# Transformer layer with rotary grouped-query attention and a ternary feed-forward

A Trainium2 kernel in Tile, and a series of changes to it. Each change is traced through the code, then its result is given.

The kernel handles the sequence in units of 512 tokens: it normalises them, projects and rotates queries and keys, attends, and finishes each unit with a tail of output projection, ternary feed-forward and normalisation. Attention is a stream of exponentials, 32 per group (four heads, or in the last unit one token tile of all heads) and 128 per unit. `window` issues up to four of them on PE and Activation, runs the maxima of later groups ahead on PE and DVE, and trails with `av_piece`. Projection and tail parts are queued by step number in `todo`, collected into `ready`, and admitted to PSUM banks by `do_parts`. Most units pass through DRAM tiles: `q_to_dram` and `stack_queries` for queries, `av_out` into `d_av` and `fetch` for the attention result. PE, DVE and Activation run in the written order in the main loop, while Tile orders Pool and the DMAs by dependencies and slots.

## The inputs

The reference program's inputs, by name, type and shape:

~~~text
L0_attn_x: float32 [8, 1024, 256]
L0_attn_Wq: float32 [256, 256]
L0_attn_Wk: float32 [256, 64]
L0_attn_Wv: float32 [256, 64]
L0_attn_Wo: float32 [256, 256]
L0_ffn_weight: float32 [256, 256]
L0_ffn_alpha: float32 [1]
L0_ffn_bias: float32 [256]
~~~

## The kernel

This version passes the check below. Parts that the changes do not touch are left out, as marked.

~~~python
from contextlib import ExitStack
import concourse.bass as bass
import concourse.tile as tile
from concourse import mybir
from concourse.masks import make_identity
from concourse._compat import with_exitstack
F32 = mybir.dt.float32
F32R = mybir.dt.float32r
AF = mybir.ActivationFunctionType
ALU = mybir.AluOpType
AX = mybir.AxisListType
PSUM = bass.MemoryType.PSUM
DRAM = bass.MemoryType.DRAM
P = 128
H = 16
HKV = 4
G = H // HKV
HD = 16
UT = 4
UQ = UT * P
EPS = 1e-5
THRESH_FACTOR = 0.7
@with_exitstack
def kernel_body(
    ctx: ExitStack,
    tc: tile.TileContext,
    x: bass.AP,
# ... lines 28 to 34 left out
    cos_q: bass.AP,
    sin_q: bass.AP,
    cos_k: bass.AP,
    sin_k: bass.AP,
    cos_kt: bass.AP,
    sin_kt: bass.AP,
    out: bass.AP,
):
    nc = tc.nc
    B, S, D = x.shape
    DK = HKV * HD
    ROT = D + DK
    QKV = ROT + DK
    ND = D // P
    NK = S // P
    UPB = S // UQ
    NU = B * UPB
    NROW = 3 * HD
    SPU = G * NK
    NSTEP = NU * SPU
    LEAD, START = 13, 10
    const = ctx.enter_context(tc.tile_pool(name="const", bufs=1))
    xp = ctx.enter_context(tc.tile_pool(name="xp", bufs=2))
    small = ctx.enter_context(tc.tile_pool(name="small", bufs=4))
    work = ctx.enter_context(tc.tile_pool(name="work", bufs=2))
    qkp = ctx.enter_context(tc.tile_pool(name="qkp", bufs=1))
    ep = ctx.enter_context(tc.tile_pool(name="ep", bufs=13))
    avp = ctx.enter_context(tc.tile_pool(name="avp", bufs=5))
    tailp = ctx.enter_context(tc.tile_pool(name="tailp", bufs=1))
    dram = ctx.enter_context(tc.tile_pool(name="dram", bufs=3, space=DRAM))
    ps_mx = ctx.enter_context(tc.tile_pool(name="ps_mx", bufs=3, space=PSUM))
    ps_e = ctx.enter_context(tc.tile_pool(name="ps_e", bufs=4, space=PSUM))
    ps_av = ctx.enter_context(tc.tile_pool(name="ps_av", bufs=1, space=PSUM))
    def load_x(u, tag, bufs):
        b, half = divmod(u, UPB)
        t = xp.tile([P, UT, D], F32, tag=tag, name=f"{tag}_{u}", bufs=bufs)
        src = x[b, half * UQ : (half + 1) * UQ, :].rearrange("(t p) d -> p t d", p=P)
        for ts in (slice(0, 2), slice(2, 4)) if u == 0 else (slice(0, 4),):
            nc.sync.dma_start(out=t[:, ts, :], in_=src[:, ts, :])
        return t
    x_sb = {0: load_x(0, "x", 2)}
    ident = const.tile([P, P], F32, name="ident")
    make_identity(nc, ident)
    mhalf = const.tile([P, 2], F32, name="mhalf")
    nc.gpsimd.memset(mhalf, -0.5)
    fill = const.tile([32, 2, P], F32, name="fill")
    for i, value in enumerate((0.0, -1.0)):
        nc.gpsimd.memset(fill[:, i, :], value)
    ident_r = const.tile([P, P], F32R, name="ident_r")
    nc.scalar.copy(ident_r, ident)
    wqkv = tailp.tile([P, ND, QKV], F32, tag="hl0", name="wqkv")
    for src, lo, n in ((w_q, 0, D), (w_k, D, DK), (w_v, ROT, DK)):
        nc.sync.dma_start(
            out=wqkv[:, :, lo : lo + n], in_=src.rearrange("(c p) n -> p c n", p=P)
        )
    cos_q_sb, sin_q_sb = (const.tile([P, S], F32, name=f"{n}_q_sb") for n in ("cos", "sin"))
    cos_k_sb = const.tile([P, NK, DK // 2], F32, name="cos_k_sb")
    sin_k_sb = const.tile([P, NK, DK], F32, name="sin_k_sb")
    nc.sync.dma_start(out=cos_k_sb, in_=cos_k)
    nc.sync.dma_start(out=sin_k_sb, in_=sin_k)
    fill_d = dram.tile([2, 32 * P], F32, tag="fill", name="fill_d", bufs=1)
# ... lines 96 to 102 left out
    cos_kt_sb, sin_kt_sb = (const.tile([P, UPB, P], F32, name=f"{n}_kt_sb") for n in ("cos", "sin"))
    nc.sync.dma_start(out=cos_kt_sb, in_=cos_kt)
    nc.sync.dma_start(out=sin_kt_sb, in_=sin_kt)
    bias_bc = const.tile([P, D], F32, name="bias_bc")
    nc.sync.dma_start(out=bias_bc, in_=bias.partition_broadcast(P))
    alpha_bc = const.tile([P, 1], F32, name="alpha_bc")
    nc.sync.dma_start(out=alpha_bc, in_=alpha.partition_broadcast(P))
    k_st, v_aug, q_st = [], [], []
    for i in range(2):
        q_st.append(const.tile([P, G, 2, UQ], F32R, name=f"q_st{i}"))
    for i in range(3):
        k_st.append(const.tile([P, 2, S], F32R, name=f"k_st{i}"))
        v_aug.append(const.tile([P, NK, HKV, 32], F32, name=f"v_aug{i}"))
    def fill_rows(st, value, lo, n):
        flat = "p c t -> p (c t)" if len(st.shape) == 3 else "p j c t -> p (j c t)"
        for a in range(2):
            dst = st[64 * a + lo : 64 * a + lo + n].bitcast(F32).rearrange(flat)
            width = dst.shape[1]
            nc.sync.dma_start(
                out=dst, in_=fill_d[value : value + 1, 0:width].to_broadcast([n, width])
            )
    def fill_constant_parts(i):
        if i > 0:
            fill_rows(k_st[i], 1, NROW, 64 - NROW)
        nc.gpsimd.memset(v_aug[i], 1.0)
    def split_hi(eng, hi, src):
        if eng is nc.gpsimd:
            eng.tensor_scalar(hi, src, 1.0, 0.0, ALU.mult, ALU.add)
        else:
            nc.scalar.copy(hi, src)
    def split_lo(eng, lo, src, hi):
        eng.tensor_tensor(lo, src, hi.bitcast(F32), ALU.subtract)
    def split(eng, hi, lo, src, hi_eng=None):
        split_hi(hi_eng or eng, hi, src)
        split_lo(eng, lo, src, hi)
    def parts_of(w, name):
        return [const.tile(list(w.shape), F32R, name=name + l) for l in "hl"]
    def by_pairs(w):
        return w[:, :, :D].rearrange("p c (m e) -> p c e m", e=2)
    def by_place(w):
        return w[:, :, :D].rearrange("p c (e m) -> p c e m", e=2)
    spare = [1]
    def psum(shape, name, dtype=F32):
        if spare[0]:
            spare[0] += 1
            if spare[0] % 7 < 3:
                return ps_mx.tile(shape, dtype, tag="sm", name=name)
        return ps_e.tile(shape, dtype, tag="se", name=name)
    wt = const.tile([P, ND, D], F32R, name="wt")
    ffn = {}
    def measure():
        ffn["ones"] = work.tile([P, P], F32, tag="qt", name="ones", bufs=1)
        nc.gpsimd.memset(ffn["ones"], 1.0)
        ffn["w"] = tailp.tile([P, ND, D], F32, tag="a0", name="fw")
        nc.sync.dma_start(out=ffn["w"], in_=ffn_w.rearrange("(c p) d -> p c d", p=P))
    def add_up():
        part = ffn["part"] = small.tile([P, 1], F32, tag="part", name="part")
        nc.vector.tensor_reduce(part, ffn["w"], AX.XY, ALU.add, apply_absolute_value=True)
    def threshold():
        tot = psum([P, 1], "tot")
        nc.tensor.matmul(tot, ffn["ones"], ffn["part"], start=True, stop=True)
        delta = ffn["delta"] = small.tile([P, 2], F32, tag="delta", name="delta")
        for i, sign in enumerate((1.0, -1.0)):
            nc.scalar.mul(delta[:, i : i + 1], tot, sign / (D * D))
    def ternarize():
        fw, delta = ffn["w"], ffn["delta"]
        nc.gpsimd.tensor_scalar(delta, delta, THRESH_FACTOR, 0.0, ALU.mult, ALU.add)
        up = ffn["up"] = tailp.tile([P, ND, D], F32, tag="a1", name="up")
        down = tailp.tile([P, ND, D], F32, tag="x10", name="down")
        nc.gpsimd.tensor_scalar(up, fw, delta[:, 0:1], None, ALU.is_gt)
        nc.gpsimd.tensor_scalar(down, fw, delta[:, 1:2], None, ALU.is_lt)
        nc.gpsimd.tensor_tensor(up, up, down, ALU.subtract)
    def transpose_ternary():
        pt = psum([P, ND, D], "pt_w")
        for oc in range(ND):
            for dc in range(ND):
                nc.tensor.transpose(
                    pt[:, dc, oc * P : (oc + 1) * P], ffn["up"][:, oc, dc * P : (dc + 1) * P], ident
                )
        nc.scalar.copy(wt, pt)
    def ln_stats(src):
        n = src.shape[1]
        mv = small.tile([P, 2, 2], F32, tag="mv", name="mv")[:, :n]
        st = small.tile([P, 2, 6], F32, tag="bnst", name="bnst")
# ... lines 187 to 190 left out
        sc = small.tile([P, 2, 2], F32, tag="lnsc", name="lnsc")[:, :, :n]
# ... lines 192 to 210 left out
    def transposed(src, tag, name, copy=nc.scalar.copy):
# ... lines 212 to 217 left out
        dst = work.tile([P, ND, 2 * P], F32R, tag=tag, name=name, bufs=2 if tag[0] == "x" else 1)
        copy(dst, pt.bitcast(F32))
        return dst
    TERMS = ((0, 0), (0, 1), (1, 0))
    def chunk(part, c):
        return part[c] if isinstance(part, list) else part[:, c]
    def product(out, left, right, terms=TERMS):
        steps = [(i, j, c) for i, j in terms for c in range(ND)]
        for k, (i, j, c) in enumerate(steps):
            nc.tensor.matmul(
                out,
                chunk(left[i], c),
                chunk(right[j], c),
                start=(k == 0),
                stop=(k == len(steps) - 1),
            )
    def columns(parts, lo, n=P):
        return [part[:, :, lo : lo + n] for part in parts]
    def rotate(eng, x, cos, sin, t2):
        for dst, table in ((t2, sin), (x, cos)):
            eng.tensor_tensor(dst, x, table.unsqueeze(1).to_broadcast(list(x.shape)), ALU.mult)
        eng.tensor_tensor(x[:, 0], x[:, 0], t2[:, 1], ALU.subtract)
        eng.tensor_tensor(x[:, 1], x[:, 1], t2[:, 0], ALU.add)
    dq = {}
    class Project:
        def __init__(self, u, eng):
# ... lines 244 to 247 left out
            if u not in (1, 2):
                xn = qkp.tile([P, UT, D], F32, tag="xn", name=f"xn_{u}", bufs=2)
                xs = qkp.tile([P, 2, UT, D], F32R, tag="hl", name=f"xs_{u}")
                self.xn = [xn[:, 2 * p : 2 * p + 2, :] for p in range(2)]
                self.xs = [[xs[:, l, 2 * p : 2 * p + 2, :] for l in range(2)] for p in range(2)]
            else:
                self.xn = [
                    tailp.tile([P, 2, D], F32, tag=f"xn{p}", name=f"xn_{u}_{p}") for p in range(2)
                ]
                self.xs = [
                    [ep.tile([P, 2, D], F32R, tag="e", name=f"xs_{u}_{p}_{l}") for l in range(2)]
                    for p in range(2)
                ]
        def stats(self, p):
            self.sc[p] = ln_stats(x_sb[self.u][:, 2 * p : 2 * p + 2, :])
        def norm(self, p, eng=None):
            src = x_sb[self.u][:, 2 * p : 2 * p + 2, :]
            ln_apply(eng or self.eng, self.xn[p], src, self.sc[p])
        def hi(self, p, eng=None):
            split_hi(eng or self.eng, self.xs[p][0], self.xn[p])
        def lo(self, p, eng=None):
            split_lo(eng or self.eng, self.xs[p][1], self.xn[p], self.xs[p][0])
        def begin(self, p):
            self.stats(p)
            self.norm(p)
            self.hi(p)
            self.lo(p)
        def x(self, p, l):
            self.xt[p, l] = transposed(self.xs[p][l], f"xt{l}", f"xt{l}_{self.u}_{p}")
        def kv(self, p):
            if p == 0:
                self.pkv = psum([P, UQ], f"pkv_{self.u}")
            xt = [self.xt[p, l] for l in range(2)]
            product(self.pkv[:, self.tokens(p)], columns(wqkv_s, D, 2 * DK), xt)
            if p == 1:
                self.kv_t = qkp.tile([P, UQ], F32, tag="kv_t", name=f"kv_t_{self.u}")
                nc.scalar.copy(self.kv_t, self.pkv)
        def v(self):
# ... lines 286 to 290 left out
            if lo == 0:
                self.k_rot = qkp.tile([P, UT, DK], F32, tag="k_rot", name=f"k_rot_{self.u}")
# ... lines 293 to 299 left out
        def rotate_k(self):
            eng, ts = self.eng, slice(self.half * UT, (self.half + 1) * UT)
            rot = self.k_rot
            t2 = work.tile([P, UT, DK], F32, tag="t2k", name=f"t2k_{self.u}", bufs=1)
# ... lines 304 to 311 left out
        def split_k(self):
            self.k_parts = qkp.tile([P, UT, 2, DK], F32R, tag="k_parts", name=f"ks_{self.u}")
            hi, lo = (self.k_parts[:, :, l] for l in range(2))
            split(self.eng, hi, lo, self.k_rot, nc.scalar)
        def k(self):
# ... lines 317 to 323 left out
            self.hl["k"] = ep.tile([P, UQ], F32R, tag="e", name=f"hlk_{self.u}")
            nc.scalar.copy(self.hl["k"], pt.bitcast(F32))
        def kv_and_dram(self):
# ... lines 327 to 329 left out
            d_k = dram.tile([DK, UQ], F32, tag="d_k", name=f"d_k_{u}")
            nc.sync.dma_start(out=d_k, in_=self.kv_t[:DK])
            self.k_rot = qkp.tile([P, 2, P], F32, tag="k_rot", name=f"k_rot_{u}")
# ... lines 333 to 335 left out
        def kt(self):
            rotate(
                self.eng, self.k_rot, cos_kt_sb[:, self.half], sin_kt_sb[:, self.half],
                work.tile([P, 2, P], F32, tag="t2k", name=f"t2k_{self.u}", bufs=1),
            )
            hl = qkp.tile([P, 2, 2, P], F32R, tag="k_parts", name=f"ks_{self.u}")
            split(self.eng, hl[:, 0], hl[:, 1], self.k_rot)
            dk = self.dk = dram.tile([2, DK, UQ], F32, tag="dk", name=f"dk_{self.u}")
# ... lines 344 to 348 left out
        def q_product(self, p):
            if self.q_rot is None:
                self.q_rot = qkp.tile([P, 2, UQ], F32, tag="xn", name=f"q_rot_{self.u}", bufs=2)
            pq = psum([P, 2, 2 * P], f"pq_{self.u}_{p}")
            for e in range(2):
                product(pq[:, e], columns(wqkv_s, e * P), [self.xt[p, l] for l in range(2)])
            nc.scalar.copy(self.q_rot[:, :, self.tokens(p)], pq)
        def tokens(self, p):
            return slice(2 * p * P, 2 * (p + 1) * P)
        def rotate_q(self, p, eng=None):
            eng = eng or self.eng
            ts = slice(self.half * UQ + 2 * p * P, self.half * UQ + 2 * (p + 1) * P)
            rot = self.q_rot[:, :, self.tokens(p)]
            t2 = work.tile([P, 2, 2 * P], F32, tag="t2", name=f"t2_{self.u}_{p}", bufs=1)
            rotate(eng, rot, cos_q_sb[:, ts], sin_q_sb[:, ts], t2)
        def split_q(self, p, parts=(0, 1), eng=None, hi_eng=None):
            if "q" not in self.hl:
                self.hl["q"] = qkp.tile([P, 2, 2, UQ], F32R, tag="hl", name=f"hlq_{self.u}")
            eng, src = eng or self.eng, self.q_rot[:, :, self.tokens(p)]
            hi, lo = (self.hl["q"][:, l, :, self.tokens(p)] for l in range(2))
            if 0 in parts:
                split_hi(hi_eng or eng, hi, src)
            if 1 in parts:
                split_lo(eng, lo, src, hi)
        def q(self, p):
            self.q_product(p)
            self.rotate_q(p)
            self.split_q(p)
        def q_to_dram(self):
            dq[self.u] = dram.tile([2, D, UQ], F32, tag="dq", name=f"dq_{self.u}")
            rows = dq[self.u].rearrange("l (b c i e) t -> l c b i (e t)", c=2, e=2, i=HD // 2)
            for l in range(2):
                for c in range(2):
                    src = self.hl["q"][64 * c : 64 * (c + 1), l].rearrange("p e t -> p (e t)")
                    nc.sync.dma_start(out=rows[l, c], in_=src.bitcast(F32))
        def stack_keys(self):
            keys = slice(self.half * UQ, (self.half + 1) * UQ)
            src = self.dk.rearrange("l (r a d) t -> a l d r t", a=2, d=HD)
            for a in range(2):
                for band, l in enumerate((0, 0, 1)):
                    row = 64 * a + HD * band
                    nc.sync.dma_start(
                        out=k_st[self.b % 3][row : row + HD, :, keys].bitcast(F32), in_=src[a, l]
                    )
    def row_pickers():
# ... lines 394 to 396 left out
        selk = tailp.tile([P, 2, P], F32R, tag="hl1", name="selk")
        nc.vector.memset(selk.bitcast(F32), 0.0)
        half = small.tile([P, P // 2], F32, tag="half", name="half", bufs=1)
# ... lines 400 to 409 left out
        shift = const.tile([P, 1], F32, name="shift")
# ... lines 411 to 413 left out
        low = const.tile([8 * UT, 1], F32, name="low")
# ... lines 415 to 418 left out
    class PickRows:
        def __init__(self, sels):
            self.sel, self.selk, self.shift = sels[:3]
        def k(self, u, r):
            ps = psum([P, UQ], f"pk_{u}_{r}")
            nc.tensor.matmul(ps, self.selk[:, r], projects[u].hl["k"], start=True, stop=True)
            nc.scalar.activation(
                k_st[0][:, r, u * UQ : (u + 1) * UQ], ps, AF.Identity, bias=self.shift
            )
        def q(self, j, c, p=None):
# ... lines 429 to 431 left out
            for k, (l, e) in enumerate(((0, 0), (0, 1), (1, 0), (1, 1))):
                nc.tensor.matmul(
                    ps,
                    self.sel[rows, l, e, j, :],
                    projects[0].hl["q"][rows, l, e, tok],
                    start=(k == 0),
                    stop=(k == 3),
# ... lines 439 to 441 left out
    def stack_queries(u):
        for a in range(2):
            for band, l in enumerate((0, 1, 0)):
                row = 64 * a + HD * band
                nc.sync.dma_start(
                    out=q_st[u % 2][row : row + HD].bitcast(F32),
                    in_=dq[u][l].rearrange("(a j c d) t -> a d j c t", c=ND, a=2, j=G)[a],
                )
        fill_rows(q_st[u % 2], 0, NROW, 64 - NROW if u == 1 else 2)
    mx = {}
    def block_queries(i, r2=slice(None)):
        u, j = divmod(i, G)
        if u < NU - 1:
            return q_st[u % 2][:, j, r2, :]
        return q_st[u % 2][:, :, r2, j * P : (j + 1) * P]
    def head_and_tile(i, r2, t):
        return r2 * UT + t if i // G < NU - 1 else 2 * t + r2
    unmeasured, taken, mhl, shifts = [[], []], [0], {}, {}
    def max_half(a):
        if taken[0] % (4 * NK) == 0:
            i = taken[0] // (4 * NK)
            mx[i] = small.tile([P, 2, 2 * UT, 2], F32, tag="mx", name=f"mx_{i}")
            late = range(2) if i == 0 else (None,)
            order = [
                (i, t, r2, ch if first is None else first)
                for first in late for t in range(UT) for r2 in range(2)
                for ch in (range(2) if first is None else (first,))
            ]
            for queue in unmeasured:
                queue.extend(order)
        return a if unmeasured[a] else 1 - a
    def max_scores(a, pool=ps_mx, tag="sm"):
        i, t, r2, ch = unmeasured[a].pop(0)
        u = i // G
        queries = block_queries(i, r2)
        queries = queries[:, t * P : (t + 1) * P] if u < NU - 1 else queries[:, t]
        rows = slice(64 * a, 64 * a + 64)
        sm = pool.tile([P, 512], F32, tag=tag, name=f"sm_{i}_{a}_{t}_{r2}_{ch}")
        nc.tensor.matmul(
            sm,
            queries[rows],
            k_st[(u // UPB) % 3][rows, r2, ch * 512 : (ch + 1) * 512],
            start=True,
            stop=True,
        )
        x = head_and_tile(i, r2, t)
        nc.vector.tensor_reduce(mx[i][:, a, x, ch : ch + 1], sm, AX.X, ALU.max)
        taken[0] += 1
        if taken[0] % (4 * NK) == 0:
            shift_join(i)
            due.append((taken[0] + (4 if i < 3 else 6), i))
    def shift_join(i):
        m = mhl[i] = small.tile([P, 2, 2, 2 * UT], F32, tag="mc", name=f"mc_{i}")
        halves = mx.pop(i).unsqueeze(2).to_broadcast([P, 2, 2, 2 * UT, 2])
        nc.vector.tensor_reduce(m, halves, AX.X, ALU.max)
    def shift_rows(i):
        m = mhl.pop(i)
        pm = psum([8 * UT, P], f"pm_{i}")
        nc.tensor.transpose(pm, m.rearrange("p a l x -> p (a l x)"), ident)
        mh = work.tile([8 * UT, P], F32R, tag="mh", name=f"mh_{i}")
        nc.scalar.copy(mh, pm)
        mhl[i] = pm, mh
    def shift_low(i):
        pm, mh = mhl.pop(i)
        ml = work.tile([8 * UT, P], F32R, tag="ml", name=f"ml_{i}")
        nc.vector.scalar_tensor_tensor(ml, mh.bitcast(F32), sels[3], pm, ALU.mult, ALU.add)
        n = 4 * UT
        for a in range(2):
            row = 64 * a + NROW
            dst = block_queries(i)[row : row + 2].bitcast(F32)
            if len(dst.shape) == 4:
                dst = dst.rearrange("l j c t -> l (j c) t")
            shifts[i] = nc.sync.dma_start(out=dst, in_=ml[n * a : n * a + n, :].bitcast(F32)).ins
    es, av_ps, av_sb, d_av = {}, {}, {}, {}
    def exp_scores(n, r2, a, sc):
        i, kt = divmod(n, NK)
        queries = block_queries(i, r2)
        rows = slice(64 * a, 64 * a + 64)
        nc.tensor.matmul(
            sc if len(queries.shape) == 2 else sc.rearrange("p (j t) -> p j t", j=G),
            k_st[(i // G // UPB) % 3][rows, r2, kt * P : (kt + 1) * P],
            queries[rows],
            start=True,
            stop=True,
        )
    def exp_half(s):
        return s % 2
    def exp_one(s, late=False):
        n, (r2, a) = s // 4, divmod(s % 4, 2)
        assert n // NK in shifts
        i, kt = divmod(n, NK)
        e = es[n, r2, a] = ep.tile([P, UQ], F32, tag="e", name=f"e_{i}_{kt}_{r2}_{a}")
        pool, tag = (ps_mx, "sm") if late and a else (ps_e, "se")
        sc = pool.tile([P, 512], F32, tag=tag, name=f"se_{i}_{kt}_{r2}_{a}")
        exp_scores(n, r2, a, sc)
        nc.scalar.activation(e, sc, AF.Exp, scale=1.0 / D**0.5)
    def av_piece(i, first, end):
        va = v_aug[(i // G // UPB) % 3]
        if first == 0:
            av_ps[0] = ps_av.tile([P, UQ], F32, tag="av", name=f"av_{i}")
        for kt in range(first // UQ, (end - 1) // UQ + 1):
            lo, hi = max(first - kt * UQ, 0), min(end - kt * UQ, UQ)
            for r in (1, 2, 3, 0):
                nc.tensor.matmul(
                    av_ps[0][32 * r : 32 * r + 32, lo:hi],
                    va[:, kt, r, :],
                    es[i * NK + kt, r // 2, r % 2][:, lo:hi],
                    start=(kt == 0 and lo == 0),
                    stop=(kt == NK - 1 and hi == UQ),
                )
    def av_out(i):
        u, j = divmod(i, G)
        a = av_sb[u, j] = avp.tile([P, UQ], F32, tag="avsb", name=f"avsb_{i}")
        if i < NU * G - 1:
            nc.scalar.copy(a, av_ps[0])
        else:
            half = UQ // 2
            nc.scalar.copy(a[:, :half], av_ps[0][:, :half])
            nc.vector.tensor_copy(a[:, half:], av_ps[0][:, half:])
        if u < NU - 1:
            if j == 0:
                d_av[u] = dram.tile([H, 32, UQ], F32, tag="d_av", name=f"d_av_{u}")
            nc.sync.dma_start(out=d_av[u][HKV * j : HKV * (j + 1)], in_=a)
    class Tail:
        width = 2
        def __init__(self, u):
            self.u = u
            self.xr = load_x(u, "xr", 1)
            self.a, self.on, self.hl, self.xt, self.x1, self.sc = {}, {}, {}, {}, {}, {}
        def new(self, what, p):
            shape, dtype = ([P, 2, 2, D], F32R) if what == "hl" else ([P, 2, D], F32)
            return tailp.tile(shape, dtype, tag=f"{what}{p}", name=f"{what}_{self.u}_{p}")
        def eng(self, p):
            return nc.gpsimd
        def copy(self, p):
            return nc.scalar.copy
        def tiles(self, p):
            return slice(self.width * p, self.width * (p + 1))
        def fetch(self):
            assert (self.u, G - 1) in av_sb
            for c in range(2):
                self.on[c] = self.new("xn", c)
                nc.sync.dma_start(
                    out=self.on[c].rearrange("p t d -> p (t d)"),
                    in_=d_av[self.u][8 * c : 8 * c + 8, 0:HD, :],
                )
            self.den = small.tile([P, UQ // 8], F32, tag="den", name=f"den_{self.u}", bufs=1)
            nc.sync.dma_start(
                out=self.den, in_=d_av[self.u][:, HD, :].rearrange("i (g t) -> i g t", g=8)
            )
        def invert(self):
            nc.vector.reciprocal(self.den, self.den)
            d_rec = dram.tile([2, 2 * HKV, UQ], F32, tag="d_rec", name=f"d_rec_{self.u}")
            nc.sync.dma_start(
                out=d_rec.rearrange("c i (g t) -> (c i g) t", g=8), in_=self.den
            )
            for c in range(2):
                self.a[c] = self.new("a", c)
                nc.sync.dma_start(
                    out=self.a[c].rearrange("p t d -> p (t d)"),
                    in_=d_rec[c].unsqueeze(1).to_broadcast([2 * HKV, HD, UQ]),
                )
        def scale(self, c):
            nc.gpsimd.tensor_tensor(self.on[c], self.on[c], self.a[c], ALU.mult)
            self.split(c)
        def heads(self, t):
            tok = slice(t * P, (t + 1) * P)
            return [
                [self.hl[c][:, l].rearrange("p t d -> p (t d)")[:, tok] for c in range(2)]
                for l in range(2)
            ]
        def split(self, p):
            hl = self.hl[p] = self.new("hl", p)
            if self.eng(p) is nc.gpsimd:
                split_hi(nc.gpsimd, hl[:, 0], self.on[p])
            else:
                self.copy(p)(hl[:, 0], self.on[p])
            split_lo(self.eng(p), hl[:, 1], self.on[p], hl[:, 0])
        def x(self, p, l):
            self.xt[p, l] = transposed(self.hl[p][:, l], f"ot{l}", f"ot{l}_{self.u}_{p}")
        def attn(self, p):
            pa = psum([P, self.width, D], f"pa_{self.u}_{p}")
            for t in range(self.width):
                product(pa[:, t, :], self.heads(self.width * p + t), wo_s)
            self.a[p] = self.new("a", p)
            self.copy(p)(self.a[p], pa)
        def add(self, p):
            x1 = self.x1[p] = self.new("x1", p)
            ln_apply(self.eng(p), x1, self.a[p], self.sc[p])
            self.eng(p).tensor_tensor(x1, x1, self.xr[:, self.tiles(p), :], ALU.add)
        def norm(self, p):
            self.on[p] = self.new("xn", p)
            ln_apply(self.eng(p), self.on[p], self.x1[p], self.sc[p])
        def stats_a(self, p):
            self.sc[p] = ln_stats(self.a[p])
            self.add(p)
        def stats_x(self, p):
            self.sc[p] = ln_stats(self.x1[p])
            self.norm(p)
            self.split(p)
        def stats_f(self, p):
            self.sc[p] = ln_stats(self.a[p])
            self.end(p)
        def ffn(self, p):
            eng = self.eng(p)
# ... lines 647 to 652 left out
            if eng is nc.gpsimd:
                nc.scalar.activation(f, pf, AF.Identity, scale=alpha_bc)
                eng.tensor_tensor(f, f, bias, ALU.add)
            else:
                eng.scalar_tensor_tensor(f, pf, alpha_bc, bias, ALU.mult, ALU.add)
        def end(self, p):
            u, f = self.u, self.a[p]
            ln_apply(self.eng(p), f, f, self.sc[p])
            self.eng(p).tensor_tensor(f, self.x1[p], f, ALU.add)
            b, half = divmod(u, UPB)
            tiles = out[b, half * UQ : (half + 1) * UQ, :].rearrange("(t p) d -> p t d", p=P)
            nc.sync.dma_start(out=tiles[:, self.tiles(p), :], in_=f)
    class LastTail(Tail):
        width = 1
        def __init__(self, u):
            super().__init__(u)
            self.xn = qkp.tile([P, UT, D], F32, tag="xn", name="xn_last", bufs=2)
        def new(self, what, p):
            i = (B - 3) % 3 if what == "x1" else (B - 2) % 3
            if what == "xn":
                return self.xn[:, p : p + 1]
            if what == "hl":
                tile = k_st[i][:, p // 2, (p % 2) * 2 * D : (p % 2 + 1) * 2 * D]
                return tile.rearrange("p (l t d) -> p l t d", l=2, t=1)
            return v_aug[i][:, 2 * p : 2 * p + 2].rearrange("p t r d -> p (t r d)").unsqueeze(1)
        def eng(self, p):
            return nc.vector if p else nc.gpsimd
        def copy(self, p):
            return nc.vector.tensor_copy if p == 1 else nc.scalar.copy
        def heads(self, t):
            return [self.xt[t, l] for l in range(2)]
        def n(self, t):
            pt = psum([P, G, HKV, 32], f"po_{self.u}_{t}")
            for j in range(G):
                nc.tensor.transpose(
                    pt[:, j].rearrange("p r d -> p (r d)"),
                    av_sb[self.u, t][:, j * P : (j + 1) * P],
                    ident,
                )
            if self.eng(t) is nc.gpsimd:
                po = work.tile([P, G, HKV, 32], F32, tag="qt", name=f"pos_{self.u}_{t}", bufs=1)
                nc.scalar.copy(po, pt)
                pt = po
            rec = small.tile([P, G, HKV], F32, tag="rec", name=f"rec_{self.u}_{t}")
# ... lines 697 to 705 left out
        def o(self, p):
            xt = transposed(self.hl[p][:, :, 0, :], "ot0", f"ot_{self.u}_{p}", self.copy(p))
            for l in range(2):
                self.xt[p, l] = xt[:, :, l * P : (l + 1) * P]
        x = o
        def sa(self, p):
            self.sc[p] = ln_stats(self.a[p])
        sf = sa
        def sx(self, p):
            self.sc[p] = ln_stats(self.x1[p])
        def warm(self, n):
            for _ in range(n):
                nc.tensor.matmul(self.junk, ident_r, k_st[1][:, 0, :UQ], start=True, stop=True)
    todo = {}
    def at(step, f, *args):
        assert step >= -START
        todo.setdefault(step, []).append((f, args))
    projects, tails = {}, {}
    def begin_project(u):
        projects[u] = Project(u, nc.gpsimd)
    def begin_tail(u):
        tails[u] = Tail(u) if u < NU - 1 else LastTail(u)
    def part(of, u, name, *args):
        getattr(of[u], name)(*args)
    wo_s = []
    def prepare_wo():
        wo = tailp.tile([P, ND, D], F32, tag="xn1", name="wo")
        rows = w_o.rearrange("(r c h d) n -> h r d c n", r=HKV, c=2, h=2)
        for i in range(2 * HKV):
            nc.sync.dma_start(out=wo[HD * i : HD * (i + 1)], in_=rows[i // HKV, i % HKV])
        wo_s.extend(parts_of(wo, "wo"))
        split(nc.gpsimd, *wo_s, wo)
    def load(u):
        x_sb[u] = load_x(u, "x", 2)
    P_PARTS = (
        (30, "begin", 0), (35, "x", 0, 0), (36, "x", 0, 1), (37, "begin", 1), (43, "x", 1, 0),
        (45, "x", 1, 1), (49, "kv_and_dram"), (51, "q", 0), (54, "kt"), (53, "v"), (55, "q", 1),
        (62, "q_to_dram"),
    )
    L_PARTS = (
        (10, "n", 0), (13, "o", 0), (15, "attn", 0), (16, "stats_a", 0), (19, "stats_x", 0),
        (21, "n", 1), (22, "x", 0), (23, "o", 1), (23, "ffn", 0), (24, "attn", 1),
        (25, "stats_a", 1), (25, "stats_f", 0), (26, "n", 2), (27, "stats_x", 1), (28, "o", 2),
        (29, "attn", 2), (29, "x", 1), (30, "stats_a", 2), (30, "ffn", 1), (31, "stats_f", 1),
    )
    T_PARTS = (
        (2, "fetch"), (7, "invert"), (8, "scale", 0), (9, "scale", 1), (12, "attn", 0),
        (15, "attn", 1), (15, "stats_a", 0), (17, "stats_a", 1), (19, "stats_x", 0),
        (23, "stats_x", 1), (24, "x", 0, 0), (25, "x", 0, 1), (26, "ffn", 0), (27, "x", 1, 0),
        (29, "x", 1, 1), (31, "ffn", 1), (31, "stats_f", 0), (33, "stats_f", 1),
    )
    P_FIRST = (47, 51, 52, 54, 57, 58, 59, 60, 62, 61, 63, 64)
    T_LAST = (2, 3, 4, 5, 9, 10, 11, 14, 17, 20, 21, 21, 22, 24, 25, 26, 23, 27)
    warm = []
    def keep_warm(n):
        for _ in range(n):
            nc.tensor.matmul(warm[0], ident_r, sels[0][:, 0, 0], start=True, stop=True)
    x_parts = [("x", p, l) for p in range(2) for l in range(2)]
    def pick(name, *args):
        getattr(picks[0], name)(*args)
    def second(name, *args):
        return lambda: getattr(projects[1], name)(*args)
    def third(name, *args):
        return lambda: getattr(projects[2], name)(*args)
    def behind_shift(i, f, *args):
        with tc.issue_after(shifts[i]):
            f(*args)
    for k, fs in enumerate((
        [second("x", 1, 0), second("x", 1, 1), second("kv", 0)],
        [second("kv", 1), (pick, "q", 0, 0, 1), (pick, "q", 0, 1, 1), second("v"),
         second("rotate_k"), second("split_k")],
        [(pick, "q", 1, 0), (keep_warm, 1)],
        [(keep_warm, 3), second("k"), (keep_warm, 4), (pick, "k", 1, 0), (pick, "k", 1, 1),
         (keep_warm, 2)],
        [(pick, "q", 1, 1), second("q_product", 0), third("stats", 0),
         third("norm", 0, nc.scalar)],
        [second("q_product", 1), third("stats", 1), third("hi", 0, nc.scalar), third("lo", 0),
         (pick, "q", 2, 0)],
        [(pick, "q", 2, 1), third("norm", 1, nc.scalar), third("hi", 1, nc.scalar),
         third("lo", 1), (keep_warm, 3), (fill_constant_parts, 1)],
        [third("x", 0, 0), (pick, "q", 3, 0), (keep_warm, 3)],
        [third("x", 0, 1), (pick, "q", 3, 1), second("rotate_q", 0), (keep_warm, 2)],
        [third("x", 1, 0), third("x", 1, 1), second("split_q", 0)],
        [third("kv_and_dram"), second("rotate_q", 1)],
        [third("v"), second("split_q", 1), second("q_to_dram")],
        [],
        [],
        [(fill_constant_parts, 2)],
        [],
        [third("q", 0)],
        [(behind_shift, 1, third("kt"))],
        [third("q", 1), (behind_shift, 1, stack_queries, 1)],
        [third("q_to_dram")],
    )):
        for f in fs:
            at(k - START, *(f if isinstance(f, tuple) else (f,)))
    def behind_latest(f, *args):
        behind_shift(max(shifts), f, *args)
    for u in range(3, NU):
        start = SPU * (u - 4)
        steps = P_FIRST if u == 3 else [k for k, *_ in P_PARTS]
        at(start + steps[0] - 6, load, u)
        if u == 3:
            for k, stage in (
                (7, measure), (9, prepare_wo), (11, add_up), (13, threshold), (15, ternarize),
                (22, transpose_ternary),
            ):
                at(k, stage)
        first = 25 if u == 4 else steps[0]
        at(start + first, begin_project, u)
        for k, (_, *p) in zip([first + (u == 4), *steps[1:]], P_PARTS):
            behind = [behind_latest] if p[0] in ("kt", "q_to_dram") else []
            at(start + k, *behind, part, projects, u, *p)
    for u in range(2, NU):
        at(SPU * (u - 1) + 1, stack_queries, u)
    for u in range(NU - 1):
        start = SPU * (u + 1)
        at(start + 1, begin_tail, u)
        steps = [k for k, *_ in T_PARTS] if u < NU - 2 else T_LAST
        for k, (_, *p) in zip(steps, T_PARTS):
            at(start + k, part, tails, u, *p)
    at(SPU * (NU - 1) + 8, begin_tail, NU - 1)
    for k, *p in L_PARTS:
        at(SPU * (NU - 1) + k, part, tails, NU - 1, *p)
    def maxima_by(s):
        return s + 4 * START + 2 * sum(s >= k for k in (28, 36, 52, 68, 84, 100))
    def banked(f, args):
        return f in (shift_rows, threshold, transpose_ternary) or (
            f is part and args[2] in ("x", "q", "v", "kv_and_dram", "attn", "ffn", "n", "o")
        )
    REGULAR = 40
    LAG = 6
    ready = []
    def at_hand():
        return bool(due) and (due[0][0] <= taken[0] or taken[0] == 4 * NSTEP)
    def waits_for_bank():
        return any(banked(*p) for p in ready) or at_hand()
    def window_size(s):
        left = 4 * NK - s % (4 * NK)
        if taken[0] == 4 * NSTEP:
            return 4 - s % 4
        size = 3 if s >= REGULAR and waits_for_bank() else 4
        return left if left < 4 else 3 if left in (5, 6) else size
    def maxima_of(s, size):
        return max(0, min(maxima_by(s + size), 4 * NSTEP) - taken[0])
    def collect(n):
        ready.extend(todo.pop(n, ()))
    def do_parts(banks):
        if at_hand():
            ready.insert(0, (shift_rows, (due.pop(0)[1],)))
        while ready:
            f, args = ready[0]
            if banked(f, args):
                if banks == 0:
                    break
                banks -= 1
            ready.pop(0)
            f(*args)
            if f is shift_rows:
                split_later.append(args[0])
    def take_low():
        while split_later:
            shift_low(split_later.pop(0))
    def start_step(n):
        for q in range(4):
            max_scores(max_half((q + 1) % 2), *((ps_e, "se") if q == 3 else ()))
            if q == 1:
                take_low()
        collect(n)
        do_parts(99)
    done, split_later, av_at = [], [], [0]
    def av_until(end):
        i, first = divmod(av_at[0], 4 * NK)
        last = end - i * 4 * NK
        last = 4 * NK if last >= 4 * NK - 2 else last
        if last > first:
            av_piece(i, first * P, last * P)
            av_at[0] += last - first
            if last == 4 * NK:
                done.append(i)
    def window(s):
        late, size = taken[0] == 4 * NSTEP, window_size(s)
        if done:
            av_out(done.pop())
        n, half, end = maxima_of(s, size), None, s + size
        first = s
        while s < end or n > 0:
            for _ in range(min(2, end - s)):
                exp_one(s, late)
                half = exp_half(s)
                s += 1
            if s - first <= 2:
                take_low()
            for _ in range(n if s == end else min(2, n)):
                half = max_half(1 - half)
                max_scores(half)
                n -= 1
        take_low()
        for step in range(first // 4, s // 4):
            collect(step)
        do_parts(4 - size if REGULAR <= first and not late else 99)
        av_until(s - (4 if late else LAG))
        return s
    E = mybir.EngineType
    due, picks = [], []
    with tc.manual_schedule(engines={E.PE, E.DVE, E.Activation, E.Pool}):
        sels = row_pickers()
        warm.append(ps_av.tile([P, UQ], F32, tag="av", name="warm"))
        keep_warm(11)
        p0 = projects[0] = Project(0, nc.vector)
        p1 = projects[1] = Project(1, nc.gpsimd)
        for p in range(2):
            p0.stats(p)
# ... lines 919 to 931 left out
        load(2)
        p2 = projects[2] = Project(2, nc.gpsimd)
        for p in x_parts:
            part(projects, 0, *p)
        p0.q_product(0)
        p0.kv(0)
# ... lines 938 to 966 left out
    with tc.manual_schedule(engines={E.PE, E.DVE, E.Activation}):
        while s < 4 * NSTEP:
            s = window(s)
        av_until(s)
        av_out(done.pop())
        assert av_at[0] == s and not (todo or due or ready or split_later or done)
    spare[0] = 1
    with tc.manual_schedule(engines={E.PE, E.DVE, E.Activation, E.Pool}):
        last = tails[NU - 1]
        last.junk = ps_av.tile([P, UQ], F32, tag="av", name="junk")
        for name, p in (
            ("stats_x", 2), ("n", 3), ("warm", 5), ("o", 3), ("warm", 4), ("attn", 3), ("x", 2),
            ("warm", 4), ("sa", 3), ("ffn", 2), ("warm", 8), ("add", 3), ("sx", 3), ("sf", 2),
            ("norm", 3), ("split", 3), ("warm", 8), ("x", 3), ("end", 2), ("warm", 4), ("ffn", 3),
            ("stats_f", 3),
        ):
            getattr(last, name)(p)
def _tables(S, D, DK):
    import numpy as np
# ... lines 986 to 997 left out
_TABLES = ["cos_q", "sin_q", "cos_k", "sin_k", "cos_kt", "sin_kt"]
_INS = [
# ... lines 1000 to 1008 left out
def kernel(**inputs):
# ... lines 1010 to 1015 left out
    tables = _tables(shape[1], shape[2], given["L0_attn_Wk"].shape[1])
    for name, table in zip(_TABLES, tables):
        given[f"rope_{name}"] = table
    arrays, args = {}, []
    for name, a in given.items():
        arrays[f"in_{name}"] = a
        args.append(
            nc.dram_tensor(
# ... lines 1024 to 1026 left out
    args.append(nc.dram_tensor("out_x", shape, F32, kind="ExternalOutput").ap())
    with tile.TileContext(nc, schedule_with_timeline_sim=True) as tc:
        kernel_body(tc, *args)
    r = run_bass_kernel_spmd(nc, [arrays], core_ids=[0])
    return r.results[0]["out_x"]
~~~

## The check

Each version is built for the chip and then run in the instruction-level simulator with its race detector on. The run must end, and the outputs must be finite and agree with the reference within bounds. A version can fail by a data race (a PSUM bank conflict among them), a semaphore race, a deadlock, NaN or inf, wrong values, a read of memory that it has not written, or a refusal by the build. The simulator fills memory that was never written with NaN and refuses most reads of bytes that still belong to an earlier tile. Tile gives a tile its slot at its first write; tiles of one tag take their slots in the order in which the code first writes them, while other ready work may be reordered; a deadlock over slots is found when the kernel is built.

## Change 1, to the kernel above

~~~diff
--- before.py
+++ after.py
@@ -58,7 +58,7 @@
     small = ctx.enter_context(tc.tile_pool(name="small", bufs=4))
     work = ctx.enter_context(tc.tile_pool(name="work", bufs=2))
     qkp = ctx.enter_context(tc.tile_pool(name="qkp", bufs=1))
-    ep = ctx.enter_context(tc.tile_pool(name="ep", bufs=13))
+    ep = ctx.enter_context(tc.tile_pool(name="ep", bufs=12))
     avp = ctx.enter_context(tc.tile_pool(name="avp", bufs=5))
     tailp = ctx.enter_context(tc.tile_pool(name="tailp", bufs=1))
     dram = ctx.enter_context(tc.tile_pool(name="dram", bufs=3, space=DRAM))
~~~

The change lowers the `ep` pool from 13 buffers to 12, so the `e` tiles written by `exp_one` share one slot fewer. Two things are to be checked: whether every `av_piece` that frees an `e` slot can run without needing the `exp_one` activation that waits for that slot, and whether the `xs` and `hlk` tiles that borrow tag `e` are released before the exponentials need their slots.

`exp_one` writes one `e` tile per exponential. `av_piece` takes 128 columns of all four `e` tiles of a `kt` per unit of `av_at`, so the four tiles of one `kt` are freed together, and `av_until` trails by `LAG = 6`. A window starting at s ends with at most 12 tiles live, except a window of four with s % 4 == 1, where s - 9 to s + 3 makes 13. There exponential s + 3 waits for the first of tiles s - 9 to s - 6 to be freed. Their last columns are read by that window's `av_piece`, which goes from s - 6 to s - 2 and reads no tile beyond s - 2, all earlier in Activation's order. `do_parts(0)` puts no banked part before it on PE, so no circle closes.

`xs_1`, `xs_2` and `hlk_1` also use tag `e`, as does `hlk_0` before the start steps. In the start table `second("x", 1, 1)` stands at position 0, `(pick, "k", 1, 1)` at 3 and `third("x", 1, 1)` at 9; `at(k - START, ...)` makes these steps -10, -7 and -1. A window collects only from step `first // 4`, which is 0 or more. These PE readers precede the exponentials and need none of them.

Verdict: it passes the check.

Result: the version passed the check.

## Change 2, to the kernel above

~~~diff
--- before.py
+++ after.py
@@ -470,13 +470,13 @@
             for queue in unmeasured:
                 queue.extend(order)
         return a if unmeasured[a] else 1 - a
-    def max_scores(a, pool=ps_mx, tag="sm"):
+    def max_scores(a):
         i, t, r2, ch = unmeasured[a].pop(0)
         u = i // G
         queries = block_queries(i, r2)
         queries = queries[:, t * P : (t + 1) * P] if u < NU - 1 else queries[:, t]
         rows = slice(64 * a, 64 * a + 64)
-        sm = pool.tile([P, 512], F32, tag=tag, name=f"sm_{i}_{a}_{t}_{r2}_{ch}")
+        sm = ps_mx.tile([P, 512], F32, tag="sm", name=f"sm_{i}_{a}_{t}_{r2}_{ch}")
         nc.tensor.matmul(
             sm,
             queries[rows],
@@ -738,9 +738,9 @@
     def load(u):
         x_sb[u] = load_x(u, "x", 2)
     P_PARTS = (
-        (30, "begin", 0), (35, "x", 0, 0), (36, "x", 0, 1), (37, "begin", 1), (43, "x", 1, 0),
+        (28, "begin", 0), (33, "x", 0, 0), (34, "x", 0, 1), (37, "begin", 1), (43, "x", 1, 0),
         (45, "x", 1, 1), (49, "kv_and_dram"), (51, "q", 0), (54, "kt"), (53, "v"), (55, "q", 1),
-        (62, "q_to_dram"),
+        (60, "q_to_dram"),
     )
     L_PARTS = (
         (10, "n", 0), (13, "o", 0), (15, "attn", 0), (16, "stats_a", 0), (19, "stats_x", 0),
@@ -811,9 +811,8 @@
                 (22, transpose_ternary),
             ):
                 at(k, stage)
-        first = 25 if u == 4 else steps[0]
-        at(start + first, begin_project, u)
-        for k, (_, *p) in zip([first + (u == 4), *steps[1:]], P_PARTS):
+        at(start + steps[0] - (u < 5), begin_project, u)
+        for k, (_, *p) in zip(steps, P_PARTS):
             behind = [behind_latest] if p[0] in ("kt", "q_to_dram") else []
             at(start + k, *behind, part, projects, u, *p)
     for u in range(2, NU):
@@ -834,6 +833,7 @@
             f is part and args[2] in ("x", "q", "v", "kv_and_dram", "attn", "ffn", "n", "o")
         )
     REGULAR = 40
+    LESS, MORE = 2, 10
     LAG = 6
     ready = []
     def at_hand():
@@ -868,7 +868,7 @@
             shift_low(split_later.pop(0))
     def start_step(n):
         for q in range(4):
-            max_scores(max_half((q + 1) % 2), *((ps_e, "se") if q == 3 else ()))
+            max_scores(max_half((q + 1) % 2))
             if q == 1:
                 take_low()
         collect(n)
~~~

The change gives every `max_scores` tile a `ps_mx` bank, moves some projection steps, and adds the unused constants `LESS` and `MORE`. Two things are to be checked: whether the three `sm` slots can serve four maxima in `start_step` beside the `psum` tiles without a circular wait, and whether `xs_4` and `hlq_3` can pass through the single `hl` slot in their new write order.

Each `sm` tile is `[P, 512]` in F32, one bank by the Trainium skill's PSUM page. `max_scores` fills it with one matmul and frees it with the `nc.vector.tensor_reduce` behind it. In the start steps two `psum` tiles outlive their function: `pkv_1`, from table position 0 to 1, and `pm`, first made when `taken[0]` reaches 36 at position 8 and read by `take_low` at `q == 1` of the next step. They never overlap and lie in `ps_e`, so three of its four slots keep turning, and in `ps_mx` a fourth maximum waits only for an earlier reader.

Project 3 runs `q` 0 at step 60 - 32 = 28, `q` 1 at 31 and `q_to_dram` at 32. Project 4's `begin` 0 is also at 28 but later in `todo[28]`, so `hlq_3` is written first; `xs_3` was last read at 26. `xs_4` then waits on Pool for `q_to_dram`. Pool is outside the main `manual_schedule`, so `split_q(1)` passes that write, and PE reads `xs_4` only at 33. Later projects reach `begin` 0 in the step of the preceding `q_to_dram`, behind it.

Verdict: it passes the check.

Result: the version passed the check.

## Change 3, on top of change 2

~~~diff
--- before.py
+++ after.py
@@ -738,9 +738,9 @@
     def load(u):
         x_sb[u] = load_x(u, "x", 2)
     P_PARTS = (
-        (28, "begin", 0), (33, "x", 0, 0), (34, "x", 0, 1), (37, "begin", 1), (43, "x", 1, 0),
-        (45, "x", 1, 1), (49, "kv_and_dram"), (51, "q", 0), (54, "kt"), (53, "v"), (55, "q", 1),
-        (60, "q_to_dram"),
+        (26, "begin", 0), (33, "x", 0, 0), (34, "x", 0, 1), (37, "begin", 1), (43, "x", 1, 0),
+        (45, "x", 1, 1), (49, "kv_and_dram"), (51, "q", 0), (52, "kt"), (53, "v"), (55, "q", 1),
+        (57, "q_to_dram"),
     )
     L_PARTS = (
         (10, "n", 0), (13, "o", 0), (15, "attn", 0), (16, "stats_a", 0), (19, "stats_x", 0),
@@ -799,8 +799,6 @@
     )):
         for f in fs:
             at(k - START, *(f if isinstance(f, tuple) else (f,)))
-    def behind_latest(f, *args):
-        behind_shift(max(shifts), f, *args)
     for u in range(3, NU):
         start = SPU * (u - 4)
         steps = P_FIRST if u == 3 else [k for k, *_ in P_PARTS]
@@ -811,10 +809,9 @@
                 (22, transpose_ternary),
             ):
                 at(k, stage)
-        at(start + steps[0] - (u < 5), begin_project, u)
+        at(start + steps[0] - 1, begin_project, u)
         for k, (_, *p) in zip(steps, P_PARTS):
-            behind = [behind_latest] if p[0] in ("kt", "q_to_dram") else []
-            at(start + k, *behind, part, projects, u, *p)
+            at(start + k, part, projects, u, *p)
     for u in range(2, NU):
         at(SPU * (u - 1) + 1, stack_queries, u)
     for u in range(NU - 1):
@@ -847,7 +844,12 @@
         size = 3 if s >= REGULAR and waits_for_bank() else 4
         return left if left < 4 else 3 if left in (5, 6) else size
     def maxima_of(s, size):
-        return max(0, min(maxima_by(s + size), 4 * NSTEP) - taken[0])
+        time = maxima_by(s + size)
+        n = time - taken[0]
+        if s >= REGULAR:
+            less = LESS if s >= 4 * 4 * NK else 0
+            n = max(time - less, min(time + MORE, taken[0] + (4 if size < 4 else 3))) - taken[0]
+        return max(0, min(n, 4 * NSTEP - taken[0]))
     def collect(n):
         ready.extend(todo.pop(n, ()))
     def do_parts(banks):
~~~

The change moves projection steps earlier, drops the `behind_latest` edges, and lets `maxima_of` vary how far the maxima run ahead within `LESS` and `MORE`. Two things are to be checked: whether the single `hl` slot can pass between `xs_4` and `hlq_3` in their new write order without a circular wait, and whether each group's entry in `shifts` exists before `exp_one` starts that group.

Project 4 starts at step 0, so its `begin` 0 at 26 writes `xs_4` before project 3's `q` 0 at 28 writes `hlq_3`. The slot returns after `x` 1 1 at step 45. Until then `hlq_3`'s writes wait on Pool, which the main `manual_schedule` leaves out, so `begin` 1 of step 37 passes them and fills the rest of `xs_4`. PE, Activation and DVE need no `hlq_3`: besides Pool's own `split_lo`, only `q_to_dram`'s DMAs read it, and `stack_queries` 3 comes at step 65. `q_rot_4` at 51 takes the `xn` slot that `xn_4` left. `hlq_4` follows at 51 and `xs_5` at 58, behind `q_to_dram` at 57. No circle closes.

From group 3 on, `shift_rows(i)` is due at `taken[0]` = 32i + 38 (the last group's once `taken[0]` is `4 * NSTEP`). From s = 84 on `taken[0]` is at least s + 50, even with `LESS` at 2, so a window ending at most at 32i - 9 finds it. If that window has no bank, the next is of three and ends by 32i - 6. The following window's `take_low` sets `shifts[i]`, and windows stop at 32i. For group 1, `maxima_by(28)` is 70 against 68, and `take_low` falls in 28 to 32; group 2 needs 100, reached at 54.

Verdict: it passes the check.

Result: the version passed the check.

## Change 4, on top of change 3

~~~diff
--- before.py
+++ after.py
@@ -578,7 +578,6 @@
         def tiles(self, p):
             return slice(self.width * p, self.width * (p + 1))
         def fetch(self):
-            assert (self.u, G - 1) in av_sb
             for c in range(2):
                 self.on[c] = self.new("xn", c)
                 nc.sync.dma_start(
@@ -755,7 +754,7 @@
         (29, "x", 1, 1), (31, "ffn", 1), (31, "stats_f", 0), (33, "stats_f", 1),
     )
     P_FIRST = (47, 51, 52, 54, 57, 58, 59, 60, 62, 61, 63, 64)
-    T_LAST = (2, 3, 4, 5, 9, 10, 11, 14, 17, 20, 21, 21, 22, 24, 25, 26, 23, 27)
+    T_LAST = (1, 3, 4, 5, 9, 10, 11, 14, 17, 20, 21, 21, 22, 24, 25, 26, 23, 27)
     warm = []
     def keep_warm(n):
         for _ in range(n):
@@ -878,8 +877,7 @@
     done, split_later, av_at = [], [], [0]
     def av_until(end):
         i, first = divmod(av_at[0], 4 * NK)
-        last = end - i * 4 * NK
-        last = 4 * NK if last >= 4 * NK - 2 else last
+        last = min(end - i * 4 * NK, 4 * NK)
         if last > first:
             av_piece(i, first * P, last * P)
             av_at[0] += last - first
~~~

The change removes the assert in `fetch`, moves the `T_LAST` fetch one step earlier, and makes `av_until` stop exactly at its lag instead of rounding up near a group's end. Two things are to be checked: whether `av_out` for a unit's last group precedes the `fetch` that reads its `d_av`, and whether the 13 `e` slots of `ep` suffice while a group's last `av_piece` is held back.

The last group of unit u ends at exponential S0 = 128(u + 1). `av_until` now reaches min(s - 6, S0), so `done` is filled only by a window ending at S0 + 6 or more, and `av_out` opens the window after it. For u = NU - 2, `T_LAST` puts `fetch` at step 1 of the next unit, collected by a window ending at S0 + 8 or more.

No project is left there. The preceding group's windows end at 4, 7, 11, 14, 17, 20, 23, 27, 30 and 32, and the last has two banks for the final `ffn`, so `ready` is empty. `taken[0]`, at most S0 + 68, is below the due mark S0 + 70. The next windows end at S0 + 4, where `av_until` stops at S0 - 2, and S0 + 8, where `do_parts` runs `fetch` before `av_until`. No assert stops it.

The `e` slots suffice: at most 13 tiles are live, s - 9 to s + 3, and 12 across the boundary. But `fetch` with c = 1 reads heads 8 to 15 of `d_av`, and heads 12 to 15 are unwritten.

Verdict: it produces NaN or inf.

Result: the version produced NaN or inf.

~~~text
NonfiniteError: d_av_14_22727 has 32768 nan elements, 50%
~~~
